# A change to a kernel

A Trainium2 kernel in raw Bass. Each change is traced through the code before it is run; then its result is given, and at the end why.

## The inputs

From the reference program:

~~~python
kernel_name = 'mk_adaln_d2_jaxref_r8_f4f94f'
~~~

The reference program's inputs, by name, type and shape:

~~~text
L0_attn_hidden_states: float32 [8, 512, 128]
L0_attn_Wq: float32 [128, 1024]
L0_attn_Wk: float32 [128, 256]
L0_attn_Wv: float32 [128, 256]
L0_attn_Wo: float32 [1024, 128]
L0_ffn_gate_w: float32 [8, 128]
L0_ffn_w1: float32 [8, 128, 512]
L0_ffn_w2: float32 [8, 512, 128]
L0_c: float32 [8, 128]
L0_wmod: float32 [128, 768]
L1_attn_w_q: float32 [128, 128]
L1_attn_w_k: float32 [128, 128]
L1_attn_w_v: float32 [128, 128]
L1_attn_w_o: float32 [128, 128]
L1_attn_rel_emb: float32 [65, 8]
L1_ffn_W1: float32 [8, 128, 512]
L1_ffn_b1: float32 [8, 512]
L1_ffn_W2: float32 [8, 512, 128]
L1_ffn_b2: float32 [8, 128]
L1_ffn_Wr: float32 [128, 8]
L1_ffn_br: float32 [8]
L1_c: float32 [8, 128]
L1_wmod: float32 [128, 768]
~~~

## The kernel

This version passes the check below. Parts that the changes do not touch are left out, as marked.

~~~python
from contextlib import ExitStack
import concourse.bass as bass
import numpy as np
from concourse import mybir
F32 = mybir.dt.float32
BF16 = mybir.dt.bfloat16
U32 = mybir.dt.uint32
ALU = mybir.AluOpType
ACT = mybir.ActivationFunctionType
AX = mybir.AxisListType
P = 128
B, S, D = 8, 512, 128
NT = S // P
BANK = 512
H0, KV0, HD0 = 16, 4, 64
PAIRS = H0 // 2
# ... lines 17 to 20 left out
GRP = 4
# ... lines 22 to 24 left out
HALF = 4
EPS = 1e-5
NEG = -1e30
# ... lines 28 to 34 stand in the diff
PARTS_K, PARTS_Q = (0, 0, 1, 1, 0, 2), (0, 1, 0, 1, 2, 0)
ROWS = HD1 * len(PARTS_K)
PARTS_OF_GROUP = ((1, 0, 4), (3, 0, 2), (3, 2, 2), (0, 0, 4), (2, 0, 2), (2, 2, 2))
NP = len(PARTS_OF_GROUP)
NG = H1 // GRP
# ... lines 40 to 42 left out
QUAD = 32
TABLES1 = QUAD + 2 * S + 4 * D + BAND_W + (NCH + 2) * P + P + 1 + HD1
SLOTS = 256
TILES = 2 * B * S // SLOTS + E - 1
TILES_OF = B * S // SLOTS
# ... lines 48 to 52 left out
class Waits:
    def __init__(self, engine):
        self.engine, self.seen = engine, {}
    def wait_ge(self, sem, value):
        if value > self.seen.get(sem.name, 0):
            self.engine.wait_ge(sem, value)
            self.seen[sem.name] = value
# ... lines 60 to 62 left out
    def mark(self, ins):
        self.n += 1
        ins.then_inc(self.sem, 1)
    def wait(self):
        self.waits.wait_ge(self.sem, self.n)
class Step:
    def __init__(self, kind, **of):
        self.kind = kind
        self.of = of
        self.aux = self.pool = self.n = None
    def __getitem__(self, name):
        return self.of[name]
class Order:
    def __init__(self, aux=0, pool=0):
        self.steps, self.aux, self.pool, self.count = [], aux, pool, {}
    def add(self, kind, aux=0, pool=0, **of):
        s = Step(kind, **of)
        s.aux, s.n = self.aux, self.count.get(kind, 0)
        self.aux += aux
        self.pool += pool
        s.pool = self.pool
        self.count[kind] = s.n + 1
        self.steps.append(s)
        return s
# ... lines 87 to 96 left out
def shape_constants():
# ... lines 98 to 100 left out
    out = {
        "rope0": np.stack([np.tile(c0, (P // HD0, 1)), np.tile(s0, (P // HD0, 1))], 1),
        "rope1": np.stack([np.tile(c1, (P // HD1, 1)), np.tile(s1, (P // HD1, 1))], 1),
# ... lines 104 to 106 left out
        "iota": np.tile(np.arange(P, dtype=np.float32), (P, 1)),
# ... lines 108 to 114 left out
    out["table2"] = np.concatenate([
        np.tile(np.arange(E) * B * S + 1, (P, NT)),
        (np.arange(2)[:, None] * B * S + n[None, :] * P).reshape(1, -1) + p[:, None],
        np.tile(np.arange(TILES_OF) * SLOTS, (P, 1)),
        np.tile(np.arange(TILES), (P, 1))], 1).astype(np.float32)
# ... lines 120 to 130 left out
def build(nc, t, out):
    ctx = ExitStack()
    with ctx:
        def sb(name, shape, dt=F32):
            return ctx.enter_context(nc.sbuf_tensor(name, shape, dt))
        def semaphore(name):
            return ctx.enter_context(nc.semaphore(name))
        psum = ctx.enter_context(nc.psum_tensor("psum", [P, 8, BANK], F32))
        xT = sb("xT", [P, B * S])
        ffw = sb("ffw", [P, 2 * E * F])
        w1 = ffw[:, 0:E * F].rearrange("p (e f) -> p e f", e=E)
        w2 = ffw[:, E * F:2 * E * F].rearrange("p (e c d) -> p e c d", e=E, c=FC)
        arena = sb("arena", [P, ARENA])
        ident = sb("ident", [P, P])
# ... lines 145 to 150 stand in the diff
        mod = sb("mod", [P, 2, 6, B])
        modg = sb("modg", [P, 2, 2, 2, B])
        prob = sb("prob", [P, 2, 4 * BANK])
        causal_f = prob[:, 0, 0:P]
        colmax = sb("colmax", [P, 2, BANK])
        rowmax = sb("rowmax", [P, 2, GRP], BF16)
        hT = sb("hT", [P, 2, S])
        rope_a = sb("rope_a", [P, 2, S])
        rope_b = sb("rope_b", [P, 2, S])
        raw = sb("raw", [P, 2, S])
        ctx_sum = sb("ctx_sum", [P, 2, 2, BANK])
# ... lines 162 to 173 left out
        def carve(shape, restart=False):
            if restart:
                Arena.at = 0
            n = int(np.prod(shape))
            a = arena[:, Arena.at:Arena.at + n]
            Arena.at += n
            assert Arena.at <= ARENA, Arena.at
            names = "abcd"[:len(shape)]
            if len(shape) == 1:
                return a
            return a.rearrange(f"p ({' '.join(names)}) -> p {' '.join(names)}",
                               **{k: v for k, v in zip(names, shape)})
# ... lines 186 to 204 stand in the diff
        Arena.at = attention_at
        onehot = carve([NT * E * CAP]).bitcast(BF16).rearrange("p (z n e c) -> p z n e c", z=2, n=NT, e=E)
# ... lines 207 to 299 left out
        def tokens_of(L, which, b):
            tok = xn1 if L else xn[:, b * NT:(b + 1) * NT, :]
            z = b % 2 if L else which == "f"
            return (tok, SC_A, SH_A, z) if which == "a" else (tok, SC_B, SH_B, z)
        def q_repeated(b, h):
# ... lines 305 to 317 stand in the diff
            return a.rearrange("p (h q) -> p h q", q=P)[:, :, c * CH:(c + 1) * CH]
        def probs_of(i):
            r, at = PROB_AT[i]
            return prob1[r][:, at // BANK:at // BANK + i + 1, :]
# ... lines 322 to 325 left out
        def band_round(r, i):
            chunks = [(q, 2 * q + r, 0) for q in range(3)]
            if r < 2:
                chunks.append((3, 6 + r, 0))
            elif i:
                chunks.append((3, r - 2, 1))
            return chunks
# ... lines 333 to 339 stand in the diff
        cm_at, cm_counts = {}, {"v": 0, "a": 0}
        units = []
# ... lines 342 to 344 left out
        cm1_at, cm1_counts = {}, {"v": 0, "a": 0}
        def finish_rotations():
# ... lines 347 to 353 stand in the diff
            if L:
                z = 0
            else:
                turned["n"] += 1
                z = turned["n"] % 2
                if any(p["z"] == z for p in turned["pending"]):
                    finish_rotations()
            s = add("project", aux=1, pool=1 if not L and b == 0 else 2, L=L, what=what, b=b, i=i, z=z,
                    prev=turned["last"][z])
            projected[L, what, b, i] = s
            turned["pending"].append(s)
        def tokens(L, which, b):
            tokened[L, which, b] = add("tokens", aux=1, L=L, which=which, b=b)
        def stat(L, which, b):
            st_of[L, which, b] = add("stat", pool=2, L=L, which=which, b=b)
        def center(L, which, b):
            centered[L, which, b] = add("center", L=L, which=which, b=b)
        def norm(L, which, b):
            normed_h[L, which, b] = add("norm", aux=1, L=L, which=which, b=b)
        def value0(b, half):
            value_of[b, half] = add("value0", aux=1, b=b, half=half)
        def out_proj(b, i):
            out_of[b, i] = add("out_proj", aux=1, b=b, i=i)
        def router0(b):
# ... lines 378 to 393 stand in the diff
            def transposed():
                sel_at[half] = add("sel_transposed", aux=1, half=half)
# ... lines 396 to 402 stand in the diff
                    units.append({"b": b, "q": q, "m": q // 2, "i": i, "k0": k0, "n": len(units)})
            def scores(u):
                add("scores", u=u)
# ... lines 406 to 441 stand in the diff
            for k, f in enumerate(steps):
                side.setdefault(first + k * (last - first + 1) // len(steps), []).append(f)
# ... lines 444 to 474 stand in the diff
            if n == 1:
                before_gather(0)
        for b in range(HALF):
# ... lines 478 to 484 stand in the diff
        slots_transposed = choose.pop()
# ... lines 486 to 539 left out
        def prepare1_steps(b):
            first = prepare1(b)
# ... lines 542 to 555 left out
        def attention1(side):
# ... lines 557 to 566 left out
            def maxima(n):
                if n < UNITS1:
                    add("maxima1", u=units1[n])
# ... lines 570 to 613 left out
        side = {-1: [lambda: qload(0), lambda: qload(1), lambda: value1(0), lambda: qmask(0), lambda: qload(2),
# ... lines 615 to 634 left out
        attention1(side)
        barrier()
# ... lines 637 to 643 stand in the diff
        d_const, d_x0, d_x, d_w0, d_wo, d_ff0, d_w1, d_iota, d_router, d_fill, d_table2 = (
            semaphore(n) for n in ("d_const", "d_x0", "d_x", "d_w0", "d_wo", "d_ff0", "d_w1", "d_iota",
                                   "d_router", "d_fill", "d_table2"))
        d_parts = {w: semaphore(f"d_parts_{w}") for w in ("key", "query")}
        d_qf = semaphore("d_qf")
        d_qraw = [semaphore(f"d_qraw{z}") for z in range(2)]
        d_stack = [{w: semaphore(f"d_stack_{w}{z}") for w in ("key", "query")} for z in range(2)]
# ... lines 651 to 663 left out
        aux_full, aux_drained, pool_done, dve_chain = (
            semaphore(n) for n in ("aux_full", "aux_drained", "pool_done", "dve_chain"))
        x_full, x_loaded, moments_ready, normed, rot_a, swapped, key_rest = (
            semaphore(n) for n in ("x_full", "x_loaded", "moments_ready", "normed", "rot_a", "swapped", "key_rest"))
        scored, colmax_dve, colmax_act, max0_full, max0_done, shifted, prob_ready, ctx_full, ctx_drained, recip = (
            semaphore(n) for n in ("scored", "colmax_dve", "colmax_act", "max0_full", "max0_done", "shifted",
                                   "prob_ready", "ctx_full", "ctx_drained", "recip"))
# ... lines 671 to 695 left out
        with nc.Block() as block:
            @block.sync
            def _(sp):
# ... lines 699 to 716 left out
                for s in order.steps:
# ... lines 718 to 736 left out
                    elif s.kind == "rotated" and s["L"]:
                        b, what = s["b"], s["what"]
# ... lines 739 to 795 left out
            def _(pe):
                w = Waits(pe)
                def mm(o, lhsT, rhs, start, stop=True):
                    return pe.matmul(o, lhsT, rhs, start=start, stop=stop, skip_group_check=True)
# ... lines 800 to 806 left out
                for s in order.steps:
# ... lines 808 to 827 left out
                    elif k == "norm":
                        tok, _, _, _ = tokens_of(s["L"], s["which"], s["b"])
# ... lines 830 to 833 left out
                        ins.then_inc(aux_full, 1)
                    elif k == "project":
# ... lines 836 to 842 left out
                        mm(psum[:, AUX, :], weight, hT[:, b % 2 if L else 0, :], True).then_inc(aux_full, 1)
                    elif k == "value0":
# ... lines 845 to 848 left out
                        ins.then_inc(aux_full, 1)
                    elif k == "scores":
# ... lines 851 to 853 left out
                        w.wait_ge(prob_ready, n - 1)
                        w.wait_ge(x_loaded, B)
                        w.wait_ge(pool_done, max(rotated[0, "query", b, 2 * q].pool, rotated[0, "query", b, 2 * q + 1].pool,
# ... lines 857 to 871 stand in the diff
                        by, value = cm_at[n]
                        w.wait_ge(colmax_ready[by], value)
                        w.wait_ge(ctx_drained, n - 1)
                        w.wait_ge(max0_done, n)
                        for h in range(GRP):
                            ins = pe.transpose(psum[:, CTX, h * P:(h + 1) * P], colmax[:, n % 2, h * P:(h + 1) * P],
                                               ident[:, :])
                        ins.then_inc(max0_full, 1)
                    elif k == "shift":
# ... lines 881 to 893 stand in the diff
                        b, m, i, n = (u[x] for x in ("b", "m", "i", "n"))
# ... lines 895 to 905 stand in the diff
                        b, g, i, h0, nh, n = (u[x] for x in ("b", "g", "i", "h0", "nh", "n"))
                        W = nh * P
                        r0 = 64 * (b % 2)
                        w.wait_ge(prob1_ready, n - 1)
                        w.wait_ge(d_stack[b % 2]["key"], stack_value(b))
                        w.wait_ge(d_stack[b % 2]["query"], stack_value(b))
# ... lines 912 to 920 left out
                        for r in range(4):
                            for q, c, before in band_round(r, i):
                                keys = slice(QUAD * q, QUAD * (q + 1))
# ... lines 924 to 937 left out
                    elif k == "shift1":
                        u = s["u"]
                        i, nh, n = u["i"], u["nh"], u["n"]
                        W = nh * P
                        w.wait_ge(max_done, n + 1)
                        for j in range(0, i + 1, BANK // W):
                            nj = min(BANK // W, i + 1 - j)
# ... lines 945 to 950 left out
                    elif k == "bv":
# ... lines 952 to 955 left out
                        for c in range(4 * half, 4 * half + 4):
                            cols = psum[:, BV, (c % 4) * P:(c % 4 + 1) * P]
# ... lines 958 to 983 left out
                    elif k == "out_proj":
                        b, i = s["b"], s["i"]
                        w.wait_ge(pool_done, late_of[b, 2 * KP - 1, i].pool)
# ... lines 987 to 993 stand in the diff
                        for n in range(NT):
                            ins = mm(psum[:, AUX, n * E:(n + 1) * E], hT[:, 1, n * P:(n + 1) * P], gate, start=(n == 0))
                        ins.then_inc(aux_full, 1)
                    elif k == "sel_load":
                        half = s["half"]
                        rows = HALF * E
# ... lines 1000 to 1005 left out
                        ins.then_inc(aux_full, 1)
                    elif k == "sel_transposed":
                        rows = HALF * E
# ... lines 1009 to 1014 left out
                        ins.then_inc(aux_full, 1)
# ... lines 1016 to 1067 left out
                    elif k == "slots":
                        r = s["r"]
                        rows = HALF * E
# ... lines 1071 to 1175 left out
            def _(act):
# ... lines 1177 to 1179 left out
                for s in order.steps:
# ... lines 1181 to 1183 left out
                    elif k == "xload":
                        b = s["b"]
                        w.wait_ge(x_full, b + 1)
                        act.copy(xT[:, b * S:(b + 1) * S], psum[:, b % 4, :]).then_inc(x_loaded, 1)
                    elif k == "tokens":
                        tok, _, _, _ = tokens_of(s["L"], s["which"], s["b"])
                        w.wait_ge(aux_full, s.aux + 1)
                        if s["L"] and s["which"] == "f":
                            act.copy(x_tokens[:, s["b"], :, :], psum[:, AUX, :].rearrange("p (n d) -> p n d", n=NT))
                        act.copy(tok, psum[:, AUX, :].rearrange("p (n d) -> p n d", n=NT)).then_inc(aux_drained, 1)
                    elif k == "norm":
                        L, b = s["L"], s["b"]
                        _, sc_row, sh_row, z = tokens_of(L, s["which"], b)
                        w.wait_ge(mod_ready, 1)
                        w.wait_ge(aux_full, s.aux + 1)
                        act.activation(hT[:, z, :], psum[:, AUX, :], ACT.Identity, scale=mod[:, L, sc_row, b:b + 1],
                                       bias=mod[:, L, sh_row, b:b + 1]).then_inc(aux_drained, 1)
                    elif k == "project":
                        z = s["z"]
                        if s["prev"]:
                            w.wait_ge(pool_done, s["prev"].pool)
                        w.wait_ge(aux_full, s.aux + 1)
                        act.copy(raw[:, z, :], psum[:, AUX, :]).then_inc(aux_drained, 1)
# ... lines 1207 to 1232 stand in the diff
                        w.wait_ge(scored1, n + 1)
                        act.copy(colmax[:, n % 2, :], slot(n)[:, 0:BANK]).then_inc(colmax1_act, 1)
                    elif k == "exp1":
                        u = s["u"]
                        G, i, h0, nh, n = (u[x] for x in ("G", "i", "h0", "nh", "n"))
                        W = nh * P
                        w.wait_ge(bv_full, 4 * G if PROB_AT[i][0] == 0 else 4 * G - 2)
                        w.wait_ge(shifted1, n + 1)
                        act.activation(probs_of(i)[:, :, h0 * P:(h0 + nh) * P],
                                       slot(n)[:, 0:(i + 1) * W].rearrange("p (j c) -> p j c", c=W), ACT.Exp,
                                       scale=HD1 ** -0.5).then_inc(prob1_ready, 1)
                    elif k == "qmask":
                        a, quarter = s["a"], s["quarter"]
                        w.wait_ge(d_w1, W1)
                        w.wait_ge(d_qraw[a % 2], 16 * GRP * (a // 2 + 1))
# ... lines 1248 to 1254 left out
                    elif k == "drain1":
                        G = s["G"]
                        w.wait_ge(folded, fold_of[G, 0, 1].n + 1)
                        if G:
                            w.wait_ge(aux_full, turn_of[G - 1].aux + 1)
                        act.copy(ctx_grp, psum[:, CTX, :]).then_inc(ctx1_drained, 1)
                    elif k == "values":
                        u = s["u"]
                        n = u["n"]
# ... lines 1264 to 1274 stand in the diff
                    elif k == "router0":
                        b = s["b"]
                        w.wait_ge(router_done, b)
                        w.wait_ge(aux_full, s.aux + 1)
                        act.copy(gexp[:, :, :], psum[:, AUX, 0:NT * E].rearrange("p (n e) -> p n e", n=NT)).then_inc(
                            aux_drained, 1)
                        w.wait_ge(r_shift, b + 1)
                        act.activation(gexp[:, :, :], gexp[:, :, :], ACT.Exp).then_inc(r_exp, 1)
                    elif k == "split_prob":
# ... lines 1284 to 1286 left out
                        act.copy(prob_parts[:, :, bs, :, 0], prob_tok[:, :, bs, :]).then_inc(split_cast, 1)
                        w.wait_ge(pool_done, s.pool - 1)
                        act.copy(prob_parts[:, :, bs, :, 1], prob_rest[:, :, bs, :]).then_inc(split_cast, 1)
                    elif k == "before_gather":
                        b = s["b"]
                        z = b % 2
                        tok = xn[:, b * NT:(b + 1) * NT, :].rearrange("p n d -> p (n d)")
                        w.wait_ge(aux_drained, drained(normed_h[0, "f", b]))
                        w.wait_ge(gathered, 2 * (b - 1))
                        act.copy(parts[z][:, 0, :], tok).then_inc(parts_cast, 1)
                        w.wait_ge(pool_done, s.pool - 1)
                        act.copy(parts[z][:, 1, :], tok).then_inc(parts_cast, 1)
# ... lines 1299 to 1314 left out
                    elif k == "gains":
                        w.wait_ge(aux_full, s.aux + 1)
                        act.copy(gain[:, 4 * s["half"]:4 * s["half"] + 4, :],
                                 psum[:, AUX, :].rearrange("p (b d) -> p b d", b=4)).then_inc(aux_drained, 1)
                    elif k == "hrow":
                        b = s["b"]
                        w.wait_ge(d_sent[b % 2], 16 * 2 * NT * (b // 2))
                        w.wait_ge(aux_full, s.aux + 1)
# ... lines 1323 to 1339 left out
            @block.vector
            def _(dve):
# ... lines 1342 to 1347 stand in the diff
                w.wait_ge(mod_exp, 1)
                chain.mark(dve.tensor_scalar(mod_e[:, :, :], mod_e[:, :, :], 1.0, None, ALU.add))
                chain.wait()
                chain.mark(dve.reciprocal(mod_e[:, :, :], mod_e[:, :, :]))
# ... lines 1352 to 1373 left out
                for s in order.steps:
# ... lines 1375 to 1377 left out
                    elif k == "stat":
                        L, which, b = s["L"], s["which"], s["b"]
                        tok, _, _, _ = tokens_of(L, which, b)
# ... lines 1381 to 1391 left out
                    elif k == "center":
                        L, which, b = s["L"], s["which"], s["b"]
                        tok, _, _, _ = tokens_of(L, which, b)
# ... lines 1395 to 1399 left out
                    elif k == "project" and not s["L"] and s["b"] == 0:
# ... lines 1401 to 1403 left out
                        if s["prev"]:
                            w.wait_ge(pool_done, s["prev"].pool)
                        dve.tensor_tensor(rope_a[:, z, :], raw[:, z, :], rope0[:, 0, :], ALU.mult).then_inc(rot_a, 1)
                    elif k == "rotated":
                        z = s["z"]
                        w.wait_ge(pool_done, s["of"].pool)
                        if s["L"] == 0 and s["b"] == 0:
                            w.wait_ge(rot_a, s["of"].n + 1)
                        dve.stream_shuffle(raw[:, z, :], rope_b[:, z, :], SWAP).then_inc(swapped, 1)
                        if s["L"] and s["what"] == "key":
                            w.wait_ge(swapped, s.n + 1)
                            w.wait_ge(pool_done, s["prev"].pool)
                            dve.scalar_tensor_tensor(rest, rope_a[:, z, :], rel0_col[:, 0:1], raw[:, z, :],
                                                     ALU.add, ALU.add).then_inc(key_rest, 1)
                    elif k == "scores":
                        u = s["u"]
                        i, n = u["i"], u["n"]
# ... lines 1421 to 1428 stand in the diff
                        w.wait_ge(max0_full, n + 1)
                        w.wait_ge(shifted, n - 1)
                        dve.tensor_reduce(rowmax[:, n % 2, :], psum[:, CTX, :].rearrange("p (h k) -> p h k", h=GRP),
                                          AX.X, ALU.max).then_inc(max0_done, 1)
# ... lines 1433 to 1439 stand in the diff
                        w.wait_ge(aux_full, s.aux + 1)
                        dve.scalar_tensor_tensor(xT[:, cols], psum[:, AUX, 0:P], mod[:, 0, GA_A, b:b + 1], xT[:, cols],
                                                 ALU.mult, ALU.add).then_inc(aux_drained, 1)
                    elif k == "router0":
# ... lines 1444 to 1457 left out
                    elif k.startswith("sel_"):
                        half = s["half"]
                        rows = HALF * E
                        area = scratch[half]
                        pw, work, sel, eq, cum = (area[0:rows, i * S:(i + 1) * S] for i in range(5))
# ... lines 1463 to 1566 left out
                    elif k == "scores1" and s["u"]["i"]:
                        u = s["u"]
                        i, n = u["i"], u["n"]
                        W = u["nh"] * P
# ... lines 1571 to 1723 left out
                for t2 in range(TILES):
# ... lines 1725 to 1729 left out
                    dve.tensor_tensor(y_sum[:, t2 % 2, :, :],
                                      psum[:, 6 + t2 % 2, 0:SLOTS].rearrange("p (s d) -> p s d", d=D),
                                      pack[:, t2 % PACKS, 2 * F + FC:PACK].unsqueeze(1).to_broadcast(
                                          [P, SLOTS // P, D]), ALU.add).then_inc(y2_drained, 1)
# ... lines 1734 to 1751 left out
            def _(pool):
                w = Waits(pool)
                chain = Chain(w, pool_done)
# ... lines 1755 to 1769 stand in the diff
                        chain.mark(pool.tensor_scalar(moments[:, :, 1], moments[:, :, 1], EPS, None, ALU.add))
                        chain.wait()
                        chain.mark(pool.tensor_tensor(rstd[:, :], moments[:, :, 1], minus_half[:, :], ALU.pow))
                    elif k == "project":
# ... lines 1774 to 1782 left out
                    elif k == "rotated":
                        L, what, b, i, z = (s[x] for x in ("L", "what", "b", "i", "z"))
                        w.wait_ge(swapped, s.n + 1)
                        if L == 0:
                            if b == 0:
# ... lines 1788 to 1796 stand in the diff
                                w.wait_ge(key_rest, b + 1)
                                whole = rest
                            else:
                                whole = qf
# ... lines 1801 to 1803 left out
                            w.wait_ge(d_parts[what], 16 * b)
# ... lines 1805 to 1812 left out
                    elif k == "late":
# ... lines 1814 to 1825 stand in the diff
                        bs = slice(half * HALF, (half + 1) * HALF)
# ... lines 1827 to 1834 left out
                    elif k == "before_gather":
                        b = s["b"]
                        z = b % 2
                        tok = xn[:, b * NT:(b + 1) * NT, :].rearrange("p n d -> p (n d)")
# ... lines 1839 to 1858 left out
                for t2 in range(TILES):
                    z = t2 % SENT
                    w.wait_ge(y2_ready, t2 + 1)
                    for h in range(SLOTS // P):
                        pool.indirect_dma_start(
                            y_dram, bass.IndirectOffsetOnAxis(ap=got[:, z, h, D:D + 1].bitcast(U32), axis=0),
                            y_out[:, z, h, :], None, bounds_check=2 * B * S - 1, oob_is_err=False).then_inc(
                                d_y[z], 16)
def kernel(**inputs):
# ... lines 1868 to 1878 stand in the diff
        "band": a["L1_attn_rel_emb"][band_index()].transpose(0, 2, 1).reshape(P, BAND_W),
        "pack": np.concatenate([
            a["L1_ffn_W1"], a["L1_ffn_W2"].reshape(E, FC, P, D).transpose(0, 2, 1, 3).reshape(E, P, F),
            a["L1_ffn_b1"].reshape(E, FC, P).transpose(0, 2, 1),
            np.broadcast_to(a["L1_ffn_b2"][:, None, :], (E, P, D))], 2)[[*range(E), E - 1]],
# ... lines 1884 to 1896 left out
~~~

## The check

Each version is built for the chip and then run in the instruction-level simulator with its race detector on. The run must end, and the outputs must be finite and agree with the reference within bounds. A version can fail by a data race, a semaphore race, a deadlock, NaN or inf, wrong values, a read of memory that it has not written, or a refusal by the build. The simulator fills memory that was never written with NaN and refuses most reads of bytes that still belong to an earlier tile.

## Change 1, to the kernel above

~~~diff
--- before.py
+++ after.py
@@ -28,7 +28,8 @@
 BAND_E0 = P + CH
 BAND_W = BAND_E0 + P
 KP = KV0 // 2
-AQ = 2 * P
+VW = KV0 * HD0
+CW = 3 * P
 NU = H0 // GRP * NT
 MAX, BV, AUX, CTX = 4, 5, 6, 7
 BACKS = 4
@@ -145,6 +146,7 @@
         ident_bf = sb("ident_bf", [P, P], BF16)
         neg_ident = sb("neg_ident", [P, P], BF16)
         ones_bf = sb("ones_bf", [P, P], BF16)
+        ones_col = sb("ones_col", [P, QUAD])
         causal = sb("causal", [P, P], BF16)
         modc = sb("modc", [P, 2, B])
         mod_e = sb("mod_e", [P, 2, B])
@@ -186,19 +188,21 @@
         xn = carve([B * NT, D], restart=True)
         wo = carve([PAIRS, D])
         gate = carve([E])
-        ctxT = carve([PAIRS, S])
+        ctxT = [None, carve([PAIRS, S])]
         attention_at = Arena.at
         wq = carve([D * H0 * HD0 // P])
         wk = carve([KP * P])
         wv = carve([KV0 * HD0])
         rope0 = carve([2, S])
         kq = ffw[:, :]
+        ctxT[0] = carve([PAIRS, S])
         qT = [carve([PAIRS, S]), kq[:, 0:PAIRS * S].rearrange("p (a s) -> p a s", a=PAIRS)]
-        kT = [carve([KP, S]), kq[:, PAIRS * S:(PAIRS + KP) * S].rearrange("p (m s) -> p m s", m=KP)]
-        v_ones = [carve([NT, KV0, P]) for _ in range(2)]
+        kq = kq[:, PAIRS * S:].rearrange("p (c r) -> p c r", c=4)
+        k_pad = [[carve([KP, S]), kq[:, par, 0:KP * S].rearrange("p (m s) -> p m s", m=KP)] for par in range(2)]
+        v0 = [kq[:, 2 + z, :].rearrange("p (n d) -> p n d", n=NT) for z in range(2)]
         select_at = Arena.at
         assert select_at + 5 * S + 9 <= ARENA
-        wmod = ctxT.rearrange("p a s -> p (a s)")[:, 0:12 * D].rearrange("p (a s) -> p a s", a=2)
+        wmod = ctxT[1].rearrange("p a s -> p (a s)")[:, 0:12 * D].rearrange("p (a s) -> p a s", a=2)
         carve([B * NT, D], restart=True)
         hid0 = carve([2, FC, 4 * CAP])
         assert Arena.at <= attention_at
@@ -305,13 +309,9 @@
             a = q_dram[b, HD1 * h:HD1 * (h + 1), :]
             return bass.AP(a.tensor, a.offset, [[0, CH], [S, HD1], [1, S]])
         def scores_of(u):
-            i, k0 = u["i"], u["k0"]
-            banks = 1 + i // 2
-            a = psum[:, k0:k0 + 2 * banks, :].rearrange("p (z k) c -> p z (k c)", z=2)[:, :, 0:(i + 1) * AQ]
-            return a.rearrange("p z (j c) -> p z j c", c=AQ)
+            return psum[:, u["k0"]:u["k0"] + u["i"] + 1, :]
         def prob_of(u):
-            a = prob[:, u["n"] % 2, 0:2 * (u["i"] + 1) * AQ]
-            return a.rearrange("p (z j c) -> p z j c", z=2, c=AQ)
+            return prob[:, u["n"] % 2, 0:(u["i"] + 1) * BANK].rearrange("p (j c) -> p j c", c=BANK)
         def slot(n):
             return psum[:, 2 * (n % 2):2 * (n % 2) + 2, :].rearrange("p k c -> p (k c)")
         def chunk(a, c):
@@ -333,7 +333,7 @@
         def band_slice(c):
             e0 = BAND_E0 - CH * c if c < NCH else BAND_E0 - P - CH * (c - NCH)
             return band[:, e0:e0 + P]
-        order = Order(pool=2)
+        order = Order(pool=3)
         add = order.add
         st_of, centered, normed_h, tokened = {}, {}, {}, {}
         projected, rotated, value_of, out_of, routed, late_of, late_at = {}, {}, {}, {}, {}, {}, {}
@@ -347,7 +347,7 @@
             while turned["pending"]:
                 p = turned["pending"].pop(0)
                 L, what, b, i, z = (p[k] for k in ("L", "what", "b", "i", "z"))
-                n_pool = (4 if what == "key" else 5) if L else 1
+                n_pool = (4 if what == "key" else 5) if L else (2 if what == "key" else 1)
                 s = add("rotated", pool=n_pool, L=L, what=what, b=b, i=i, z=z, of=p, prev=turned["last"][z])
                 rotated[L, what, b, i] = turned["last"][z] = s
         def project(L, what, b, i):
@@ -378,16 +378,14 @@
             routed[b] = add("router0", aux=1, b=b)
         def prepare0(b):
             first = [lambda: stat(0, "a", b), lambda: center(0, "a", b), lambda: norm(0, "a", b)]
-            keys = [lambda i=i: project(0, "key", b, i) for i in range(KP)]
-            queries = [lambda i=i: project(0, "query", b, i) for i in range(PAIRS)]
-            return (first + [keys[0], *queries[0:4], lambda: value0(b, 0), lambda: value0(b, 1)],
-                    [keys[1], *queries[4:]])
+            for i in range(KP):
+                first.append(lambda i=i: project(0, "key", b, i))
+            for i in range(PAIRS):
+                first.append(lambda i=i: project(0, "query", b, i))
+            return first + [lambda: value0(b, 0), lambda: value0(b, 1)]
         def finish0(b):
-            def tok_stat():
-                tokens(0, "f", b)
-                stat(0, "f", b)
             return ([lambda i=i: out_proj(b, i) for i in (3, 1, 2, 0)] +
-                    [tok_stat, lambda: center(0, "f", b), lambda: norm(0, "f", b), lambda: router0(b)])
+                    [lambda: tokens(0, "f", b), lambda: stat(0, "f", b), lambda: center(0, "f", b), lambda: norm(0, "f", b), lambda: router0(b)])
         def select(half):
             def load():
                 add("sel_load", aux=1, half=half)
@@ -396,7 +394,7 @@
             return ([load] + [lambda r=r: add("sel_eight", half=half, r=r) for r in range(CAP // 8)] +
                     [lambda k=k: add(k, half=half) for k in ("sel_threshold", "sel_choice", "sel_slots")] +
                     [transposed])
-        def attention(order_of_units, side, end):
+        def attention(order_of_units, first, side, late_side, end):
             st = units
             for b in range(B):
                 for q, i, k0 in order_of_units:
@@ -406,36 +404,31 @@
                 by = "v" if u["i"] else "a"
                 cm_counts[by] += 1
                 cm_at[u["n"]] = (by, cm_counts[by])
-            def maxima(u):
-                add("maxima", u=u)
-            def values(u):
-                add("values", u=u)
             def late(u):
                 late_of[u["b"], u["q"], u["i"]] = late_at[u["n"]] = add("late", pool=1, u=u)
-            for f in side.get(-1, []):
+            for f in first:
                 f()
                 finish_rotations()
             scores(st[0])
-            maxima(st[0])
+            add("maxima", u=st[0])
             scores(st[1])
             for n, u in enumerate(st):
                 add("shift", u=u)
                 add("exp", u=u)
-                if n:
-                    values(st[n - 1])
-                work = side.get(n, [])
-                for f in work[0:len(work) // 2]:
+                for f in side.get(n, []):
                     f()
                 if n + 1 < len(st):
-                    maxima(st[n + 1])
+                    add("maxima", u=st[n + 1])
                 if n + 2 < len(st):
                     scores(st[n + 2])
+                if n:
+                    add("values", u=st[n - 1])
                 finish_rotations()
-                for f in work[len(work) // 2:]:
-                    f()
                 if n:
                     late(st[n - 1])
-            values(st[-1])
+                for f in late_side.get(n, []):
+                    f()
+            add("values", u=st[-1])
             end()
             late(st[-1])
         def spread_steps(side, steps, first, last):
@@ -444,31 +437,39 @@
         def barrier():
             add("barrier")
         add("xload", b=0)
-        first, rest0 = prepare0(0)
+        prepare_steps = [prepare0(b) for b in range(B)]
+        STAT, CENTER, NORM, K0, K1, Q0, V0 = 0, 1, 2, 3, 4, 5, 5 + PAIRS
         def all_x():
             for b in range(1, B):
                 add("xload", b=b)
-        side = {-1: first + [all_x, lambda: add("constant_parts", pool=1)]}
+        side, late_side = {}, {}
         for b in range(B):
+            n = b * NU
+            for k, step in ((1, K1), (2, Q0 + 4), (3, Q0 + 5), (5, Q0 + 6), (6, Q0 + 7)):
+                side.setdefault(n + k, []).append(prepare_steps[b][step])
+            if b + 1 < B:
+                for k, step in ((7, NORM), (9, V0 + 1), (10, K0), (11, Q0), (13, Q0 + 2), (14, Q0 + 3)):
+                    side.setdefault(n + k, []).append(prepare_steps[b + 1][step])
+                for k, step in ((4, STAT), (5, CENTER), (8, V0), (11, Q0 + 1)):
+                    late_side.setdefault(n + k, []).append(prepare_steps[b + 1][step])
             if b:
-                for k, f in enumerate(finish0(b - 1)):
-                    side.setdefault(b * NU + k, []).append(f)
-            for k, f in enumerate(rest0):
-                side.setdefault(b * NU + k, []).append(f)
-            if b + 1 < B:
-                first, rest0 = prepare0(b + 1)
-                for k, f in zip((1, 2, *range(6, 15)), first):
-                    side.setdefault(b * NU + k, []).append(f)
+                out0, out1, out2, out3, tok, stat_f, center_f, norm_f, router = finish0(b - 1)
+                for k, f in ((0, out0), (4, out1), (8, out2), (12, out3), (15, norm_f)):
+                    side.setdefault(n + k, []).append(f)
+                for k, f in ((12, tok), (13, stat_f), (14, center_f), (15, router)):
+                    late_side.setdefault(n + k, []).append(f)
             if b == HALF + 1:
-                spread_steps(side, select(0), b * NU, (b + 2) * NU - 1)
+                spread_steps(late_side, select(0), n, n + 2 * NU - 1)
+        first = prepare_steps[0]
+        first = [*first[STAT:K1], *first[Q0:Q0 + 4], *first[V0:], all_x, lambda: add("constant_parts", pool=2)]
         order0 = [(q, i, k0) for q in range(2 * KP) for i, k0 in ((3, 0), (1, 4), (2, 0), (0, 4))]
-        attention(order0, side, barrier)
+        attention(order0, first, side, late_side, barrier)
         def split_prob(half):
             split_at[half] = add("split_prob", pool=2, half=half)
         def before_gather(b):
             parts_at[b] = add("before_gather", pool=2, b=b)
         last_steps = finish0(B - 1)
-        for n, f in enumerate(last_steps[0:5]):
+        for n, f in enumerate(last_steps[0:6]):
             f()
             if n == 0:
                 split_prob(0)
@@ -478,7 +479,7 @@
             if b + 1 < HALF:
                 before_gather(b + 1)
             add("gather", b=b)
-            for f in last_steps[5 + b:6 + b]:
+            for f in last_steps[6 + b:7 + b]:
                 f()
         choose = select(1)
         choose.pop(0)()
@@ -637,7 +638,6 @@
         for _, f in route2(B - 1):
             f()
         UNITS = B * NU
-        constants_of = [s for s in order.steps if s.kind == "constant_parts"]
         v_constants = [s for s in order.steps if s.kind == "v_constants"][0]
         POOL_KINDS = ("constant_parts", "stat", "project", "rotated", "late", "split_prob", "before_gather",
                       "v_constants")
@@ -857,15 +857,12 @@
                                                  rotated[0, "key", b, m].pool))
                         for j in range(i + 1):
                             for par in range(2):
-                                rows = slice(HD0 * par, HD0 * (par + 1))
-                                mm(scores_of(u)[:, par, j, :].rearrange("p (a q) -> p a q", a=2),
-                                   kT[z][rows, m, j * P:(j + 1) * P], qT[z][rows, 2 * q:2 * q + 2, i * P:(i + 1) * P],
-                                   start=(j % 2 == 0))
+                                mm(scores_of(u)[:, j, 256 * par:256 * (par + 1)].rearrange("p (a q) -> p a q", a=2),
+                                   k_pad[par][z][:, m, j * P:(j + 1) * P],
+                                   qT[z][:, 2 * q:2 * q + 2, i * P:(i + 1) * P], start=(par == 0))
                         w.wait_ge(consts_ready, 1)
-                        for par in range(2):
-                            ins = mm(scores_of(u)[:, par, i, :], ident_bf[:, :],
-                                     causal[:, :].unsqueeze(1).to_broadcast([P, 2, P]), False)
-                        ins.then_inc(scored, 1)
+                        mm(scores_of(u)[:, i, :], ident_bf[:, :],
+                           causal[:, :].unsqueeze(1).to_broadcast([P, GRP, P]), False).then_inc(scored, 1)
                     elif k == "maxima":
                         u = s["u"]
                         n = u["n"]
@@ -881,13 +878,10 @@
                         u = s["u"]
                         i, n = u["i"], u["n"]
                         w.wait_ge(max0_done, n + 1)
-                        for h in range(GRP):
-                            par, a = divmod(h, 2)
-                            for j in range(0, i + 1, 2):
-                                nj = min(2, i + 1 - j)
-                                ins = mm(scores_of(u)[:, par, j:j + nj, a * P:(a + 1) * P],
-                                         rowmax[:, n % 2, h:h + 1].to_broadcast([P, P]),
-                                         neg_ident[:, :].unsqueeze(1).to_broadcast([P, nj, P]), False)
+                        for j in range(i + 1):
+                            for h in range(GRP):
+                                ins = mm(scores_of(u)[:, j, h * P:(h + 1) * P],
+                                         rowmax[:, n % 2, h:h + 1].to_broadcast([P, P]), neg_ident[:, :], False)
                         ins.then_inc(shifted, 1)
                     elif k == "values":
                         u = s["u"]
@@ -895,11 +889,14 @@
                         w.wait_ge(prob_ready, n + 1)
                         w.wait_ge(aux_drained, drained(value_of[b, 1]))
                         w.wait_ge(ctx_drained, n)
-                        w.wait_ge(max0_done, min(n + 2, UNITS))
-                        for par in range(2):
-                            for j in range(i + 1):
-                                ins = mm(psum[:, CTX, par * AQ:(par + 1) * AQ], v_ones[b % 2][:, j, 2 * m + par, :],
-                                         prob_of(u)[:, par, j, :], start=(par + j == 0))
+                        w.wait_ge(max0_done, min(n + 3, UNITS))
+                        for j in range(i + 1):
+                            for c in range(3):
+                                for h in range(GRP):
+                                    d0 = HD0 * (2 * m + h // 2) + QUAD * c
+                                    ins = mm(psum[QUAD * h:QUAD * (h + 1), CTX, c * P:(c + 1) * P],
+                                             v0[b % 2][:, j, d0:d0 + QUAD] if c < 2 else ones_col[:, :],
+                                             prob_of(u)[:, j, h * P:(h + 1) * P], start=(j + c == 0))
                         ins.then_inc(ctx_full, 1)
                     elif k == "scores1":
                         u = s["u"]
@@ -987,7 +984,7 @@
                         w.wait_ge(d_wo, WO)
                         w.wait_ge(aux_drained, s.aux)
                         for p in range(PAIRS):
-                            ins = mm(psum[:, AUX, 0:P], wo[:, p, :], ctxT[:, p, i * P:(i + 1) * P], start=(p == 0))
+                            ins = mm(psum[:, AUX, 0:P], wo[:, p, :], ctxT[b % 2][:, p, i * P:(i + 1) * P], start=(p == 0))
                         ins.then_inc(aux_full, 1)
                     elif k == "router0":
                         w.wait_ge(aux_drained, max(s.aux, drained(normed_h[0, "f", s["b"]])))
@@ -1207,26 +1204,22 @@
                     elif k == "value0":
                         b, half = s["b"], s["half"]
                         w.wait_ge(aux_full, s.aux + 1)
-                        w.wait_ge(pool_done, 2 if b % 2 == 0 else constants_of[0].pool)
                         if b >= 2:
                             w.wait_ge(ctx_full, (b - 1) * NU)
-                        act.copy(v_ones[b % 2][:, 2 * half:2 * half + 2, :, 0:HD0],
-                                 psum[:, AUX, :].rearrange("p (n k d) -> p n k d", n=2, k=KV0)).then_inc(aux_drained, 1)
+                        act.copy(v0[b % 2][:, 2 * half:2 * half + 2, :],
+                                 psum[:, AUX, :].rearrange("p (n d) -> p n d", n=2)).then_inc(aux_drained, 1)
                     elif k == "scores" and s["u"]["i"] == 0:
                         u = s["u"]
                         n = u["n"]
                         w.wait_ge(max0_full, n - 1)
                         w.wait_ge(scored, n + 1)
-                        act.copy(colmax[:, n % 2, :].rearrange("p (z c) -> p z c", z=2),
-                                 scores_of(u)[:, :, 0, :]).then_inc(colmax_act, 1)
+                        act.copy(colmax[:, n % 2, :], scores_of(u)[:, 0, :]).then_inc(colmax_act, 1)
                     elif k == "exp":
                         u = s["u"]
                         n = u["n"]
                         w.wait_ge(ctx_full, n - 1)
                         w.wait_ge(shifted, n + 1)
-                        act.activation(prob_of(u).rearrange("p z j c -> p z (j c)"),
-                                       scores_of(u).rearrange("p z j c -> p z (j c)"), ACT.Exp,
-                                       scale=HD0 ** -0.5).then_inc(prob_ready, 1)
+                        act.activation(prob_of(u), scores_of(u), ACT.Exp, scale=HD0 ** -0.5).then_inc(prob_ready, 1)
                     elif k == "scores1" and s["u"]["i"] == 0:
                         n = s["u"]["n"]
                         w.wait_ge(max_full, n - 1)
@@ -1264,11 +1257,7 @@
                         w.wait_ge(ctx_full, n + 1)
                         if n >= 2:
                             w.wait_ge(pool_done, late_at[n - 2].pool)
-                        for par in range(2):
-                            rows, cols = slice(HD0 * par, HD0 * (par + 1)), slice(AQ * par, AQ * (par + 1))
-                            act.copy(ctx_sum[rows, 0, n % 2, 0:AQ], psum[0:HD0, CTX, cols])
-                            ins = act.copy(ctx_sum[rows, 1, n % 2, 0:AQ], psum[HD0:P, CTX, cols])
-                        ins.then_inc(ctx_drained, 1)
+                        act.copy(ctx_sum[:, 0, n % 2, 0:CW], psum[:, CTX, 0:CW]).then_inc(ctx_drained, 1)
                     elif k == "back1":
                         w.wait_ge(aux_full, s.aux + 1)
                         act.copy(ctx1T, psum[:, AUX, :]).then_inc(aux_drained, 1)
@@ -1342,6 +1331,7 @@
                 w = Waits(dve)
                 chain = Chain(w, dve_chain)
                 dve.memset(ones_bf[:, :], 1.0)
+                dve.memset(ones_col[:, :], 1.0)
                 w.wait_ge(d_const, CONST)
                 dve.tensor_copy(ident_bf[:, :], ident[:, :])
                 dve.tensor_scalar(neg_ident[:, :], ident[:, :], -1.0, None, ALU.mult)
@@ -1421,8 +1411,7 @@
                         if i:
                             w.wait_ge(max0_full, n - 1)
                             w.wait_ge(scored, n + 1)
-                            dve.tensor_reduce(colmax[:, n % 2, :].rearrange("p (z c) -> p z c", z=2),
-                                              scores_of(u).rearrange("p z j c -> p z c j"),
+                            dve.tensor_reduce(colmax[:, n % 2, :], scores_of(u).rearrange("p j c -> p c j"),
                                               AX.X, ALU.max).then_inc(colmax_dve, 1)
                     elif k == "maxima":
                         n = s["u"]["n"]
@@ -1433,7 +1422,7 @@
                     elif k == "late":
                         n = s["u"]["n"]
                         w.wait_ge(ctx_drained, n + 1)
-                        dve.reciprocal(ctx_sum[:, 1, n % 2, 0:AQ], ctx_sum[:, 1, n % 2, 0:AQ]).then_inc(recip, 1)
+                        dve.reciprocal(ctx_sum[:, 0, n % 2, 2 * P:CW], ctx_sum[:, 0, n % 2, 2 * P:CW]).then_inc(recip, 1)
                     elif k == "out_proj":
                         b, i = s["b"], s["i"]
                         cols = slice(b * S + i * P, b * S + (i + 1) * P)
@@ -1755,15 +1744,17 @@
                 def after_last(ins):
                     chain.mark(ins)
                 chain.mark(pool.memset(minus_half[:, :], -0.5))
-                chain.wait()
-                chain.mark(pool.memset(v_ones[0][:, :, :, HD0:P], 1.0))
+                for par in range(2):
+                    chain.wait()
+                    chain.mark(pool.memset(k_pad[par][0][HD0 * (1 - par):HD0 * (2 - par), :, :], 0.0))
                 for s in order.steps:
                     k = s.kind
                     if k == "barrier":
                         meet_all(pool, s)
                     elif k == "constant_parts":
-                        chain.wait()
-                        chain.mark(pool.memset(v_ones[1][:, :, :, HD0:P], 1.0))
+                        for par in range(2):
+                            chain.wait()
+                            chain.mark(pool.memset(k_pad[par][1][HD0 * (1 - par):HD0 * (2 - par), :, :], 0.0))
                     elif k == "stat":
                         chain.wait()
                         w.wait_ge(moments_ready, s.n + 1)
@@ -1788,9 +1779,15 @@
                                 w.wait_ge(rot_a, s["of"].n + 1)
                             if b >= 2:
                                 w.wait_ge(scored, (b - 1) * NU)
-                            whole = (kT if what == "key" else qT)[b % 2][:, i, :]
-                            chain.wait()
-                            chain.mark(pool.tensor_tensor(whole, rope_a[:, z, :], raw[:, z, :], ALU.add))
+                            if what == "key":
+                                for par in range(2):
+                                    rows = slice(HD0 * par, HD0 * (par + 1))
+                                    chain.wait()
+                                    chain.mark(pool.tensor_tensor(k_pad[par][b % 2][rows, i, :], rope_a[rows, z, :],
+                                                                  raw[rows, z, :], ALU.add))
+                            else:
+                                chain.wait()
+                                chain.mark(pool.tensor_tensor(qT[b % 2][:, i, :], rope_a[:, z, :], raw[:, z, :], ALU.add))
                         else:
                             which = 0 if what == "key" else 1
                             if what == "key":
@@ -1814,12 +1811,12 @@
                         u = s["u"]
                         b, q, i, n = (u[x] for x in ("b", "q", "i", "n"))
                         w.wait_ge(recip, n + 1)
-                        if b:
-                            w.wait_ge(aux_full, out_of[b - 1, i].aux + 1)
-                        chain.wait()
-                        chain.mark(pool.tensor_tensor(ctxT[:, 2 * q:2 * q + 2, i * P:(i + 1) * P],
-                                                      ctx_sum[:, 0, n % 2, 0:AQ].rearrange("p (a q) -> p a q", a=2),
-                                                      ctx_sum[:, 1, n % 2, 0:AQ].rearrange("p (a q) -> p a q", a=2),
+                        if b >= 2:
+                            w.wait_ge(aux_full, out_of[b - 2, i].aux + 1)
+                        chain.wait()
+                        chain.mark(pool.tensor_tensor(ctxT[b % 2][:, 2 * q:2 * q + 2, i * P:(i + 1) * P],
+                                                      ctx_sum[:, 0, n % 2, 0:2 * P].rearrange("p (c q) -> p c q", c=2),
+                                                      ctx_sum[:, 0, n % 2, 2 * P:CW].unsqueeze(1).to_broadcast([P, 2, P]),
                                                       ALU.mult))
                     elif k == "split_prob":
                         half = s["half"]
@@ -1868,11 +1865,12 @@
     import concourse.bacc as bacc
     from concourse.bass_utils import run_bass_kernel_spmd
     a = {k: np.ascontiguousarray(v) for k, v in inputs.items()}
-    heads = np.arange(H0).reshape(KP, 2, H0 // KV0).transpose(0, 2, 1).reshape(-1)
-    by_pairs = (heads[:, None] * HD0 + np.arange(HD0)).reshape(-1)
+    rows = np.arange(H0 * HD0).reshape(KP, 2, 2, 2, 2, QUAD)
+    by_pairs = rows.transpose(0, 2, 3, 1, 4, 5).reshape(-1)
+    by_quads = rows.transpose(0, 2, 4, 1, 3, 5).reshape(-1)
     arrays = {
         "x": a["L0_attn_hidden_states"], "Wq": a["L0_attn_Wq"][:, by_pairs], "Wk": a["L0_attn_Wk"],
-        "Wv": a["L0_attn_Wv"], "Wo": a["L0_attn_Wo"][by_pairs], "gateT": a["L0_ffn_gate_w"].T, "L0_w1": a["L0_ffn_w1"], "L0_w2": a["L0_ffn_w2"],
+        "Wv": a["L0_attn_Wv"], "Wo": a["L0_attn_Wo"][by_quads], "gateT": a["L0_ffn_gate_w"].T, "L0_w1": a["L0_ffn_w1"], "L0_w2": a["L0_ffn_w2"],
         "L0_cT": a["L0_c"].T, "L0_wmod": a["L0_wmod"], "L1_cT": a["L1_c"].T, "L1_wmod": a["L1_wmod"],
         "w_qT": a["L1_attn_w_q"].T, "w_kT": a["L1_attn_w_k"].T, "w_vT": a["L1_attn_w_v"].T,
         "w_oT": a["L1_attn_w_o"].T, "rel_emb": a["L1_attn_rel_emb"],
~~~

### Trace

1. The hunks, in order.
 - Constants: `AQ` goes; `VW`, `CW = 384` arrive.
 - SBUF: `ones_col` [128,32] is added. `ctxT` becomes a pair, `k_pad` replaces `kT`, `v0` replaces `v_ones`, and `wmod` aliases `ctxT[1]`.
 - `scores_of`, `prob_of`: bank `k0+j` now holds key block j for four heads.
 - `Order(pool=3)`; a layer 0 key rotation counts 2 on `pool_done`; `constant_parts` counts 2.
 - `prepare0`, `finish0`, `attention` and the side schedule: a new step order, in which `values` moves behind `maxima` and `scores`.
 - Tail: `last_steps[0:6]`; `constants_of` is removed.
 - PE: `scores`, `shift`, `values` (bank CTX, `max0_done` wait now `n+3`), `out_proj`.
 - ACT: `value0`, colmax copy, `exp`, `values` drain. DVE: `ones_col`, `tensor_reduce`, `reciprocal`.
 - Pool: memsets, key adds, `late`. Host: `by_pairs`, `by_quads`.

2. Space. `ctxT[0]` adds 8*512 = 4096 floats to the arena. The two `v_ones` took 2*4*4*128 = 4096 floats and are gone. `k_pad[par][0]` is evaluated for par 0 and 1, so does `carve([KP, S])` run twice? The inner list is built for each par, `[[carve(...), kq[:, par, ...]] for par in range(2)]`, so it runs twice: 2*1024 floats against 1024 for `kT`. Net arena growth is 1024 floats, 4096 bytes. Whether `select_at + 5 * S + 9 <= ARENA` still holds depends on `ARENA`, whose definition is left out. No guess is made. In `ffw`, `kq[:, 4096:]` is split by 4; `v0` needs r = 1024 for d = 256, hence 2*E*F = 8192. E and F are left out too.

3. Head layout. `rows` has axes (m, x1, x2, x3, x4, r), with head 8m+4x1+2x2+x3 and d = 32*x4+r. `by_pairs` puts pair 4m+2x2+x3 at row 64*x1+d, the same as the old expression. Scores put par = x1, a = x3 at columns 256*par+128*a, so h = 2*par+a. `k_pad[par]` has zeros in the other half, so the K=128 product picks only that parity. The value slice `d0 = HD0 * (2 * m + h // 2) + QUAD * c` is KV head 2m+x1, dims 32c to 32c+31. Output partition is 32h+r = 64*x1+32*x3+r, pair 2q+c. `by_quads` gives pair 4m+2x2+x4 and row 64*x1+32*x3+r. They match. The sum in column block 2 fills all 32 rows of quadrant h, so the broadcast multiply is right.

4. PSUM flags. In `scores`, par 0 starts each bank and par 1 writes 256:512 without start. The Trainium skill's PSUM page says the start clears bits over the whole bank in the quadrants written, so par 1 overwrites; the causal matmul then adds. In `values`, `start=(j + c == 0)` starts once per quadrant h at j=0, c=0, and c=1,2 find clear bits. Quadrants are independent. Both close.

5. Constants. Pool marks before the loop: `minus_half` plus two memsets, 3, equal to `Order(pool=3)`. `constant_parts` marks 2, key rotation marks 2. Both agree. `finish0` now gives nine entries, which matches the nine-name unpacking. `first[STAT:K1]` is stat, center, norm, K0; `first[V0:]` with V0 = 13 is the two value0 steps.

6. `ctxT[b % 2]` in `late` waits for `out_of[b - 2, i]`. The reader of the same half is `out_proj` of b-2, so the wait covers it.

7. The new attention order on the PE. Prelude: scores 0, maxima 0, scores 1. Iteration 0: shift 0, maxima 1, scores 2. Iteration 1: shift 1, side, maxima 2, scores 3, values 0. Iteration 2: shift 2, maxima 3, scores 4, values 1. Previously iteration 1 ran values 0 before maxima 2.

8. Question: do the waits of `maxima` agree with that? These lines lie between the hunks and are unchanged:
 `w.wait_ge(ctx_drained, n - 1)` and `w.wait_ge(max0_done, n)`, with n the unit.
 `ctx_drained` is incremented by ACT in `values`, once per unit, after `w.wait_ge(ctx_full, n + 1)`. After unit k it stands at k+1; the wait `ctx_drained, n` in PE `values` and `ctx_drained, n + 1` in DVE `late` confirm the count.
 - maxima 0: value -1, no wait is emitted by `Waits`.
 - maxima 1: value 0, none emitted.
 - maxima 2: value 1. It needs unit 0 drained, so `ctx_full` ≥ 1, so PE `values` 0 complete.
 PE `values` 0 stands after maxima 2 in `order.steps`, and the PE block walks those steps in order. The wait is a blocking one on that instruction stream, so values 0 is never issued.

9. Could another path raise `ctx_drained`? Its printed increments are only the ACT drain of `values`. Layer 1 has `ctx1_drained`, another semaphore, and it comes after the barrier. Could a reorder on the PE save it? The Trainium skill's TensorE page lets only weight loads be pulled ahead; matmuls stay in program order.

10. The changed wait in `values` makes the cycle explicit: `w.wait_ge(max0_done, min(n + 3, UNITS))` for unit 0 asks for 3, which means maxima 2 reduced by DVE. Maxima 2 asks for `ctx_drained` ≥ 1, which means values 0. Each needs the other whatever the issue order. A middle unit would show the same: values 50 asks for maxima 52, and maxima 52 asks for `ctx_drained` 51, values 50. The last unit, 127, has `min` = 128 and would not be needed to form the cycle.

11. What happens before unit 2? Scores 0 and 1 use banks 0–3 and 4–5, scores 2 uses banks 0–2 after `prob_ready` ≥ 1. `x_loaded` guards banks 0–3. `ones_col` is written by DVE ahead of its other constants and is first read in values 0, behind DVE's `max0_done`. Colmax reuse waits for `max0_full` n-1. The early `value0` copies to `v0[0]` have their reader behind `aux_drained`. No printed line gives an earlier race.

12. Weighing. The cycle at maxima 2 and values 0 is certain on every schedule and is met in the second attention iteration. The only rival that could come first is the arena assertion of step 2, which cannot be settled from the printed lines. The forecast is that the PE stands at the wait `ctx_drained` ≥ 1 of maxima 2, with ACT, DVE and Pool stopping behind it: a deadlock.

Verdict before the run: it deadlocks (chance of passing: 2 in 100).

### Result

The version deadlocked.

~~~text
DeadlockException: Deadlock detected!
simulate(): machine quiescent with 45 timeline(s) still parked — deadlock:
  core 0 I-1767: parked on SemWait { wait: SyncWait { sync_type: semaphore, id: 193, ant_name: Some("ctx_drained"), wait_mode: sem_ge_imm, wait_value: Some(1), wait_reg: None }, receive_overhead_ns: 29 }
  core 0 I-21061: parked on SemWait { wait: SyncWait { sync_type: semaphore, id: 185, ant_name: Some("scored"), wait_mode: sem_ge_imm, wait_value: Some(4), wait_reg: None }, receive_overhead_ns: 8 }
[cut]
~~~

## Trying a fix

Step 8 of the trace found this fault: `ctx_drained` with `wait_value` 1 is the PE wait `n - 1` of maxima 2, ahead of values 0. The `scored` wait for 4 is ACT's copy for unit 3. Maxima n now follows values n-3, whose drain makes the count `n - 2`.

~~~diff
--- before.py
+++ after.py
@@ -869,5 +869,5 @@
                         by, value = cm_at[n]
                         w.wait_ge(colmax_ready[by], value)
-                        w.wait_ge(ctx_drained, n - 1)
+                        w.wait_ge(ctx_drained, n - 2)
                         w.wait_ge(max0_done, n)
                         for h in range(GRP):
~~~

Before maxima n the last user of bank CTX is now values n-3, and `ctx_drained` at n-2 says ACT has copied it out. Values n still waits for `max0_done` n+3 and `ctx_drained` n, so the bank alternates without a cycle. No space or count of increments changes. The risk is a second fault in left-out lines, such as an alias of `ctxT` or the AUX order, that the early stop hid; the printed waits show none. Chance of passing: 88 in 100.

The patched version passed the check.

The pass confirms that `n - 2` cures the deadlock and keeps the later place of `values`; the patched version was not run on a chip. No order beyond the bank's need is added, and nothing is given up. The forecast's "Values n still waits for `max0_done` n+3" is false for units 126 and 127, where `min(n + 3, UNITS)` gives 128. Moving `add("values", u=st[n - 1])` back alone would not break the cycle: values 0 would still wait for `max0_done` 3, which maxima 2 must give. That wait would have to go back to `min(n + 2, UNITS)` too, and the reorder would be undone.

## Why change 1 failed

The deciding rule comes from the code: one PE program in `order.steps` order, with a blocking wait. Before the change the same line was safe, because values n-2 was issued before maxima n. The Trainium skill's TensorE page lets only LDWEIGHTS be pulled ahead of matmuls in flight, so a chip would hang too (not run).

The trace in hindsight. The forecast was right. Steps 8 and 10 decided it and hold. Step 11 is wrong in a detail that decides nothing: DVE writes `ones_bf` before `ones_col`, so `ones_col` is not ahead of all its other constants.

Step 2 rested on left-out values of `ARENA`, E and F, and step 12 kept the arena assertion open. The result settles that doubt: the build ended and the simulator ran. The patched version has the same allocations. Its pass also supports, in the simulator, the head layout of step 3, the bank flags of step 4, the `pool_done` counts of step 5 and the `ctxT` reuse of step 6, though no run tested any of these alone.

To carry over. When a change moves one step behind another on an in-order engine, recount every wait of the step that now comes first, unchanged lines between the hunks included, against the increments that its predecessors in the new order can still give.
